# A change to a kernel

A Trainium2 kernel in raw Bass. Each change is traced through the code before it is run; then its result is given, and at the end why.

## The inputs

The reference program's inputs, by name, type and shape:

~~~text
x: float32 [16, 512, 128]
adj: float32 [512, 512]
L0_gnn_alpha_train: float32 [512]
L0_gnn_w: float32 [128, 128]
L0_gnn_d: float32 [128]
L0_gnn_fc_in_w: float32 [128, 128]
L0_gnn_fc_in_b: float32 [128]
L0_ffn_router_w: float32 [8, 128]
L0_ffn_w1: float32 [8, 128, 128]
L0_ffn_b1: float32 [8, 128]
L0_ffn_w2: float32 [8, 128, 128]
L0_ffn_b2: float32 [8, 128]
~~~

## The kernel

This version passes the check below. Parts that the changes do not touch are left out, as marked.

~~~python
import concourse.bass as bass
from concourse import mybir
from contextlib import ExitStack
from math import comb as binomial
FP32 = mybir.dt.float32
F32R = mybir.dt.float32r
I32 = mybir.dt.int32
ALU = mybir.AluOpType
ACT = mybir.ActivationFunctionType
AX = mybir.AxisListType
P = 128
STEPS = 8
DT = 1.0 / STEPS
EPS = 1e-5
BABY = 3
LAG = 5
RING = 6
def build(nc, x, adj, alpha, w, d, fc_w, fc_b, router_w, w1, b1, w2, b2, comb_rows, out):
    B, N, D = x.shape
    E = router_w.shape[0]
    NT = N // P
    GB = 2
    GROUPS = B // GB
    T = NT * GB
# ... lines 25 to 31 stand in the diff
    with ctx:
        def sb(name, shape, dt=FP32):
            return ctx.enter_context(nc.sbuf_tensor(name, shape, dt))
# ... lines 35 to 42 stand in the diff
        ones = sb("ones", [P, P], F32R)
        dclip = sb("dclip", [P, 1])
        LT = sb("LT", [P, BABY, 2, NT, N], F32R)
        M = sb("M", [P, 2, BABY, BABY, D], F32R)
# ... lines 47 to 55 stand in the diff
        xn = sb("xn", [P, NT, GB, D])
        xg = sb("xg", [P, NT, GB, D])
        x0 = sb("x0", [P, NT, GB, D])
        x0s = sb("x0s", [P, 2, NT, GB, D], F32R)
        GT = sb("GT", [P, GB, BABY, 2, N], F32R)
        y1s = GT[:, 1].rearrange("p i s n -> p (i s n)")[:, 0:2 * T * D] \
            .rearrange("p (s t b c) -> p s t b c", s=2, t=NT, b=GB)
        Q = sb("Q", [P, BABY, NT, GB, D])
        y1 = Q[:, 2]
        x1 = Q[:, 0]
        Rp = Q[:, 2].rearrange("p t b c -> p (t b) c")
        scr = sb("scr", [P, 2, K, D])
        SK = scr[:, 0]
        crep = scr[:, 1]
        z = scr[:, 0, 0:T, :].rearrange("p (t b) c -> p t b c", b=GB)
        res = scr[:, 1, 0:T, :].rearrange("p (t b) c -> p t b c", b=GB)
        bn = sb("bn", [P, 2, T, 6])
        mv = sb("mv", [P, 2, 3, T])
        ve = sb("ve", [P, 2, T])
        rstd = sb("rstd", [P, 2, T])
        shift = sb("shift", [P, T])
        zT = sb("zT", [P, 2, GB, N], F32R)
# ... lines 78 to 86 stand in the diff
        Lnat = work[:, 0:4]
        w12_raw = work[:, 0:4].rearrange("p (k r) n -> p k (r n)", k=2).rearrange("p k (e c) -> p k e c", c=D)
        w_raw = work[:, 4, 0:2 * P].rearrange("p (k c) -> p k c", c=P)
        wT = work[:, 4, 2 * P:4 * P].rearrange("p (k c) -> p k c", c=P)
        scs = sb("scs", [P, RING, 2, N], F32R)
        Lns = scs[:, 0:NT, :, :].rearrange("p r s n -> p s r n")
        y2s = scs[:, 0:NT].rearrange("p r s n -> p (r s n)")[:, 0:2 * T * D] \
# ... lines 94 to 101 stand in the diff
            if i % E < 6:
                return GT[:, i // E].rearrange("p i s n -> p (i s) n")[:, i % E, :].bitcast(FP32)
            return Q[:, 1 + i // E].rearrange("p t b c -> p (t b c)").rearrange("p (r n) -> p r n", n=N)[:, i % E - 6, :]
        bank = [ctx.enter_context(nc.psum_tensor(f"bank{i}", [P, 512], FP32)) for i in range(8)]
        rows_in, alpha_in, w_in, fc_in, w12_in, b2_in = (
            sem(n) for n in ("rows_in", "alpha_in", "w_in", "fc_in", "w12_in", "b2_in"))
        adj_in = [sem(f"adj_in{t}") for t in range(NT)]
        adj_scaled = sem("adj_scaled")
        pool_const, pool_own = sem("pool_const"), sem("pool_own")
        rows_t, w_t, cols_ready, sig_exp = sem("rows_t"), sem("w_t"), sem("cols_ready"), sem("sig_exp")
# ... lines 112 to 122 left out
        small_ready, b2_zero = sem("small_ready"), sem("b2_zero")
# ... lines 124 to 130 left out
        x0t_mm, x0t_hi, x0t_lo = sem("x0t_mm"), sem("x0t_hi"), sem("x0t_lo")
        gt_mm, gt_hi, gt_lo = sem("gt_mm"), sem("gt_hi"), sem("gt_lo")
        q_mm, q_ready = sem("q_mm"), sem("q_ready")
        y2_hi, y2_lo = sem("y2_hi"), sem("y2_lo")
        y1_mm, y1_add = sem("y1_mm"), sem("y1_add")
        y1_hi, y1_lo = sem("y1_hi"), sem("y1_lo")
        xq_ready = sem("xq_ready")
        h8_mm, x1_add = sem("h8_mm"), sem("x1_add")
        z_ready, res_ready = sem("z_ready"), sem("res_ready")
        zt_mm, zt_hi, zt_lo = sem("zt_mm"), sem("zt_hi"), sem("zt_lo")
# ... lines 141 to 147 stand in the diff
        sc_hi, down_mm = sem("sc_hi"), sem("down_mm")
        sc_lo = sem("sc_lo")
        yt_copied, ot_mm = sem("yt_copied"), sem("ot_mm")
# ... lines 151 to 157 stand in the diff
        H8_BANK = [4, 5, 6, 7]
        REP_ITEMS = [0, 2, 6, 8, 14]
        REP_BANK, REP_PE = [3, 7], 6
        Z_SCALE, Z_ITEM = 4, 10
        UP_BANK, SUM_BANK = [4, 5, 6], [0, 1]
# ... lines 163 to 175 stand in the diff
            engine.wait_ge(sc_lo, ITEMS * h + i + 1)
        block = ctx.enter_context(nc.Block())
        @block.sync
        def _(sp):
            sp.sem_inc(out_add, 1)
            sp.sem_inc(out_stored, 1)
            sp.dma_start(alpha_rows[:, :], alpha.rearrange("(t p) -> t p", p=P)).then_inc(alpha_in, 16)
            def load_x(g):
                for b in range(GB):
                    sp.dma_start(xn[:, :, b, :], of_group(x_v, g, b)).then_inc(x_in[b], 16)
            def next_x(g):
                sp.wait_ge(x0_ready, g)
                sp.wait_ge(xg_copied, g)
                load_x(g)
            def store(h):
                for b in range(GB):
                    sp.wait_ge(out_add, 1 + GB * h + b + 1)
                    sp.dma_start(of_group(out_v, h, b), outs[:, b, :, :]).then_inc(out_stored, 16)
            for t in range(NT):
                sp.dma_start(Lnat[:, t, :], adj[t * P:(t + 1) * P, :]).then_inc(adj_in[t], 16)
            sp.dma_start(w_raw[:, 0, :], w).then_inc(w_in, 16)
            for k, src in ((D_COL, d), (FB_COL, fc_b)):
                sp.dma_start(rows[k - NT:k - NT + 1, :], src.rearrange("(o p) -> o p", o=1)).then_inc(rows_in, 16)
            for k, src in ((B1_COL, b1), (RT_COL, router_w)):
                sp.dma_start(rows[k - NT:k - NT + E, :], src).then_inc(rows_in, 16)
# ... lines 201 to 225 stand in the diff
                    sp.wait_ge(y1_add, NT * g + NT)
                replicate(h, 2, 2, 0, 6)
                if g is not None:
                    sp.wait_ge(h8_mm, NT * g + NT)
                replicate(h, 3, 6, 1, 0)
                replicate(h, 4, 2, 1, 6)
            next_x(1)
            sp.wait_ge(lnat_summed, 1)
            sp.dma_start(w12_raw[:, 0], w1.rearrange("e c f -> c e f")).then_inc(w12_in, 16)
            sp.dma_start(w12_raw[:, 1], w2.rearrange("e f c -> f e c")).then_inc(w12_in, 16)
            next_x(2)
            with sp.Fori(1, GROUPS - 2) as g:
# ... lines 238 to 245 left out
            sp.wait_ge(out_stored, 1 + 32 * GROUPS)
        @block.gpsimd
        def _(pool):
            nc.gpsimd.memset(ident[:, :], 0.0).then_inc(pool_own, 1)
            pool.wait_ge(pool_own, 1)
            nc.gpsimd.affine_select(out=ident[:, :], in_=ident[:, :], compare_op=ALU.not_equal, fill=1.0,
                                    base=0, pattern=[[-1, P]], channel_multiplier=1).then_inc(pool_const, 1)
            nc.gpsimd.iota(rank_i[:, :, :], pattern=[[0, T], [-1, E]], base=E, channel_multiplier=0)
            nc.gpsimd.memset(b2_raw, 0.0).then_inc(b2_zero, 1)
            nc.gpsimd.memset(nhalf[:, :], -0.5).then_inc(pool_own, 1)
            pool.wait_ge(pool_own, 2)
            nc.gpsimd.tensor_copy(rank[:, :, :], rank_i[:, :, :]).then_inc(pool_const, 1)
            def inverse_root(n, g):
                pool.wait_ge(ln_ve[n], g + 1)
                nc.gpsimd.tensor_tensor(rstd[:, n, :], ve[:, n, :], nhalf[:, :], ALU.pow).then_inc(ln_rstd[n], 1)
                if n == 0:
                    pool.wait_ge(ln_rstd[0], 2 * g + 1)
                    nc.gpsimd.tensor_tensor(shift[:, :], mv[:, 0, 0, :], rstd[:, 0, :], ALU.mult).then_inc(ln_rstd[0], 1)
            def residual(h):
                pool.wait_ge(z_ready, GB * h + GB)
                pool.wait_ge(out_add, 1 + GB * h)
                nc.gpsimd.tensor_tensor(res, x1, z, ALU.add).then_inc(res_ready, 1)
            inverse_root(0, 0)
            def iteration(g, first=False, final=False):
                if not first:
# ... lines 271 to 274 left out
            iteration(0, first=True)
# ... lines 276 to 280 left out
        def _(act):
            def high(dst, src):
                return nc.scalar.activation(dst, src, ACT.Copy)
            act.wait_ge(cols_ready, 1)
            nc.scalar.activation(node[:, 0, :], cols[:, A_COL:A_COL + NT], ACT.Exp, scale=-1.0).then_inc(sig_exp, 1)
            def scale_x0(g):
                act.wait_ge(ln_rstd[0], 2 * g + 2)
                for t in range(T):
# ... lines 289 to 291 left out
            def high_x0(g):
                act.wait_ge(x0_ready, g + 1)
                for b in range(GB):
                    high(x0s[:, 0, :, b], x0[:, :, b]).then_inc(x0_hi, 1)
            def copy_x(g):
                act.wait_ge(x0_ready, g + 1)
                if not (isinstance(g, int) and g == 0):
                    act.wait_ge(xq_ready, g)
                high(xg[:, :, :, :], xn[:, :, :, :]).then_inc(xg_copied, 1)
            def high_x0t(g, banks=X0_BANK):
                for b in range(GB):
                    act.wait_ge(x0t_mm, GB * g + b + 1)
                    high(GT[:, b, 0, 0, :], bank[banks[b]][:, :]).then_inc(x0t_hi, 1)
            def high_gt(g, k, turn):
                act.wait_ge(gt_mm, 2 * GB * g + turn + 1)
                high(GT[:, k // 2, 1 + k % 2, 0, :], bank[GT_BANK[k]][:, :]).then_inc(gt_hi, 1)
            def high_lt(k, tiles=range(NT)):
                for a in tiles:
                    act.wait_ge(lt_mm, NT * k + a + 1)
                    high(LT[:, k, 0, a, :], bank[4 + a][:, :]).then_inc(lt_hi, 1)
            def high_natural(t):
                act.wait_ge(lnat_ready, t + 1)
                high(Lns[:, 0, t], Lnat[:, t, :]).then_inc(lnat_hi, 1)
# ... lines 315 to 334 left out
            high(M[:, 0], SK.rearrange("p (j i) c -> p j i c", i=BABY)).then_inc(m_hi, 1)
            high_lt(2, [1])
            act.wait_ge(w12_in, 32)
            for k in range(2):
                high((w1s, w2s)[k][:, 0], w12_raw[:, k]).then_inc(wsp_hi, 1)
                high_lt(2, [2 + k])
            def copy_sum(h, b):
                act.wait_ge(down_mm, ITEMS * h + E * (b + 1))
                if b:
                    act.wait_ge(ot_mm, GB * h + b)
                high(yT[:, :], bank[SUM_BANK[b]][:, :]).then_inc(yt_copied, 1)
            def high_z(g, b, banks=ZT_BANK):
                act.wait_ge(zt_mm, GB * g + b + 1)
                high(zt_part(0, b), bank[banks[b]][:, :]).then_inc(zt_hi, 1)
            def route_tanh(h):
                act.wait_ge(rt_pre, h + 1)
                nc.scalar.activation(rm[:, 4, :], rm[:, 3, :], ACT.Tanh, scale=0.5).then_inc(rt_tanh, 1)
            def move_zt(h):
# ... lines 353 to 363 stand in the diff
                    act.wait_ge(down_mm, ITEMS * h + i - RING + 1)
                high(scs[:, i % RING, 0, :], scaled[:, i % 3, :]).then_inc(sc_hi, 1)
            def experts(h, g=None, more=False):
                for i in range(ITEMS):
                    act.wait_ge(up_mm, ITEMS * h + i + 1)
                    if i >= 2:
                        act.wait_ge(sc_ready, ITEMS * h + i - 1)
                    e = i % E
                    nc.scalar.activation(hid[:, i % 2, :], bank[UP_BANK[i % 3]][:, :], ACT.Gelu,
                                         bias=cols[:, B1_COL + e:B1_COL + e + 1]).then_inc(gelu_done, 1)
# ... lines 374 to 389 left out
            def iteration(g, first=False, final=False):
                if not first:
                    move_zt(g - 1)
                    high_gt(g, 3, 3)
                for p in range(2):
                    act.wait_ge(q_ready, T * g + NT * (p + 1))
                    high(y2s[:, 0, 2 * p:2 * p + 2], Q[:, 2, 2 * p:2 * p + 2]).then_inc(y2_hi, 1)
                    if p == 0 and not first:
# ... lines 398 to 401 left out
                for t in range(NT):
                    act.wait_ge(y1_add, NT * g + t + 1)
                    high(y1s[:, 0, t], y1[:, t]).then_inc(y1_hi, 1)
                if not final:
                    copy_x(g + 1)
                if first:
# ... lines 408 to 421 left out
            iteration(0, first=True)
# ... lines 423 to 428 left out
        def _(dve):
            v = nc.vector
            def low(dst, src, hi):
                return v.tensor_tensor(dst, src, hi.bitcast(FP32), ALU.subtract)
            def ln_stats(n, g, src, t):
                v.bn_stats(bn[:, n, t, :], src[:, t // GB, t % GB, :]).then_inc(ln_own[n], 1)
            def ln_var(n, g):
                mean_e, mean_o = bn[:, n, :, 1], bn[:, n, :, 4]
                if n == 0 and not (isinstance(g, int) and g == 0):
                    dve.wait_ge(ln_rstd[0], 2 * g)
                dve.wait_ge(ln_own[n], LN_OWN * g + T)
                v.tensor_tensor(mv[:, n, 1, :], mean_e, mean_o, ALU.subtract)
                v.tensor_tensor(mv[:, n, 2, :], bn[:, n, :, 2], bn[:, n, :, 5], ALU.add)
                v.tensor_tensor(mv[:, n, 0, :], mean_e, mean_o, ALU.add).then_inc(ln_own[n], 1)
                dve.wait_ge(ln_own[n], LN_OWN * g + T + 1)
                v.tensor_tensor(mv[:, n, 1, :], mv[:, n, 1, :], mv[:, n, 1, :], ALU.mult)
                v.tensor_scalar(mv[:, n, 0, :], mv[:, n, 0, :], -0.5, None, ALU.mult)
                v.tensor_scalar(mv[:, n, 2, :], mv[:, n, 2, :], 1.0 / D, EPS, ALU.mult, ALU.add).then_inc(ln_own[n], 1)
                dve.wait_ge(ln_own[n], LN_OWN * g + T + 2)
                v.scalar_tensor_tensor(out=ve[:, n, :], in0=mv[:, n, 1, :], scalar=0.25, in1=mv[:, n, 2, :],
                                       op0=ALU.mult, op1=ALU.add).then_inc(ln_ve[n], 1)
# ... lines 450 to 453 left out
            def normalise(n, dst, src, t):
                return v.tensor_scalar(dst[:, t // GB, t % GB, :], src[:, t // GB, t % GB, :],
                                       mv[:, n, 0, t:t + 1], rstd[:, n, t:t + 1], ALU.add, ALU.mult)
            def scale_first_x0():
                dve.wait_ge(ln_rstd[0], 1)
                for t in range(T):
                    last = normalise(0, x0, xn, t)
                last.then_inc(x0_ready, 1)
            def scale_z(g, b, half):
                if b == 0 and half == 0:
                    dve.wait_ge(ln_rstd[1], g + 1)
                for t in (2 * half, 2 * half + 1):
                    last = normalise(1, z, x1, GB * t + b)
                if half == 1:
                    last.then_inc(z_ready, 1)
            own = [0]
            def step(ins):
                own[0] += 1
                ins.then_inc(set_own, 1)
                dve.wait_ge(set_own, own[0])
            def low_lt(k, tiles=range(NT)):
                for a in tiles:
                    dve.wait_ge(lt_hi, NT * k + a + 1)
                    low(LT[:, k, 1, a, :], bank[4 + a][:, :], LT[:, k, 0, a, :]).then_inc(lt_lo, 1)
            def low_x0(g, b):
                dve.wait_ge(x0_hi, GB * g + b + 1)
                low(x0s[:, 1, :, b], x0[:, :, b], x0s[:, 0, :, b]).then_inc(x0_lo, 1)
            def low_x0t(g, b, banks=X0_BANK):
                dve.wait_ge(x0t_hi, GB * g + b + 1)
                low(GT[:, b, 0, 1, :], bank[banks[b]][:, :], GT[:, b, 0, 0, :]).then_inc(x0t_lo, 1)
            def low_gt(g, k, turn):
                dve.wait_ge(gt_hi, 2 * GB * g + turn + 1)
                low(GT[:, k // 2, 1 + k % 2, 1, :], bank[GT_BANK[k]][:, :],
                    GT[:, k // 2, 1 + k % 2, 0, :]).then_inc(gt_lo, 1)
            def power_out(n, first, count, src):
                dve.wait_ge(pow_mm, n)
                v.tensor_copy(Rp[:, first - 1:first - 1 + count, :],
                              src[:, 0:count * P].rearrange("p (k c) -> p k c", c=P)).then_inc(pow_ready, 1)
            dve.wait_ge(rows_t, 1)
            v.tensor_copy(cols[:, 0:NT], bank[0][:, 0:NT]).then_inc(cols_ready, 1)
            dve.wait_ge(sig_exp, 1)
            step(v.tensor_scalar(node[:, 1, :], node[:, 0, :], 1.0, None, ALU.add))
            step(v.reciprocal(node[:, 2, :], node[:, 1, :]))
            v.tensor_scalar(node[:, 3, :], node[:, 2, :], DT * 0.5, None, ALU.mult).then_inc(node_ready, 1)
            step(v.tensor_scalar(node[:, 0, :], node[:, 2, :], -DT * 0.5, 1.0 - DT, ALU.mult, ALU.add))
            dve.wait_ge(pool_const, 1)
            def diagonal(t):
                dve.wait_ge(adj_scaled, t + 1)
                diag = Lnat[:, t, t * P:(t + 1) * P]
                v.scalar_tensor_tensor(out=diag, in0=ident[:, :], scalar=node[:, 0, t:t + 1],
                                       in1=diag, op0=ALU.mult, op1=ALU.add).then_inc(lnat_ready, 1)
            def low_natural(t):
                dve.wait_ge(lnat_hi, t + 1)
                low(Lns[:, 1, t], Lnat[:, t, :], Lns[:, 0, t]).then_inc(lnat_lo, 1)
# ... lines 508 to 513 left out
            dve.wait_ge(rows_t, 2)
            dve.wait_ge(w_t, 1)
            v.tensor_copy(cols[:, NT:], bank[1][:, 2 * P:2 * P + E + 2 + E]).then_inc(cols_ready, 1)
            dve.wait_ge(cols_ready, 2)
            step(v.tensor_scalar(dclip[:, :], cols[:, D_COL:D_COL + 1], 0.0, 1.0, ALU.max, ALU.min))
            v.tensor_copy(wT[:, 0, :], bank[1][:, 0:P])
            v.tensor_scalar(wT[:, 1, :], bank[1][:, 0:P], dclip[:, :], None, ALU.mult).then_inc(wt_ready, 1)
# ... lines 521 to 524 left out
            v.tensor_scalar(Rp[:, 0, :], bank[1][:, P:2 * P], DT, None, ALU.mult).then_inc(pow_ready, 1)
            low_lt(1, [0])
            v.tensor_scalar(ident_dt, ident[:, :], DT, None, ALU.mult)
            v.tensor_scalar(ones[:, :], ident[:, :], 0.0, 1.0, ALU.mult, ALU.add).then_inc(ones_ready, 1)
# ... lines 529 to 531 left out
            for t in range(2):
                v.tensor_reduce(node[:, 4, t:t + 1], Lnat[:, t, :], AX.X, ALU.add)
# ... lines 534 to 537 left out
            for t in range(2, NT):
                last = v.tensor_reduce(node[:, 4, t:t + 1], Lnat[:, t, :], AX.X, ALU.add)
            last.then_inc(lnat_summed, 1)
            power_out(3, 5, 4, bank[1])
            def sum_powers(i):
                for k in range(STEPS - i):
                    last = v.scalar_tensor_tensor(out=SK[:, k, :], in0=Rp[:, i - 1, :], scalar=DT * binomial(k + i, i),
                                                  in1=ident_dt if i == 1 else SK[:, k, :],
                                                  op0=ALU.mult, op1=ALU.add)
                step(last)
            def evacuate_crep(c):
                dve.wait_ge(crep_mm, c + 1)
                for r in range(BABY):
                    k = STEPS - (BABY * c + r)
                    last = v.tensor_scalar(crep[:, k, :], bank[CREP_BANK[c]][:, r * D:(r + 1) * D],
                                           float(binomial(STEPS, k)), None, ALU.mult)
                last.then_inc(crep_ready, 1)
            dve.wait_ge(pow_ready, 4)
            sum_powers(1)
            low_lt(1, [3])
            sum_powers(2)
            low_gt(0, 0, 0)
            low_gt(0, 2, 1)
            for c in range(BABY):
                evacuate_crep(c)
            for b in range(GB):
# ... lines 564 to 572 stand in the diff
                    k = STEPS - (BABY * c + r)
                    src = bank[FR_BANK[c]][:, r * D:(r + 1) * D]
                    if k == STEPS:
                        last = v.tensor_copy(SK[:, k, :], src)
                    else:
                        last = v.scalar_tensor_tensor(out=SK[:, k, :], in0=src, scalar=float(binomial(STEPS, k)),
                                                      in1=ident_dt if k == STEPS - 1 else SK[:, k, :],
                                                      op0=ALU.mult, op1=ALU.add)
                last.then_inc(m_sum, 1)
                if c == 0:
# ... lines 583 to 589 left out
            low(M[:, 1], SK.rearrange("p (j i) c -> p j i c", i=BABY), M[:, 0]).then_inc(m_lo, 1)
            low_lt(2, [1])
            def bias_term(i):
                cj = crep.rearrange("p (j i) c -> p j i c", i=BABY)
                for t in range(NT):
                    last = v.scalar_tensor_tensor(out=bias[:, t], in0=cj[:, :, i, :], scalar=node[:, 3 + i, t:t + 1],
                                                  in1=cj[:, :, 0, :] if i == 1 else bias[:, t],
                                                  op0=ALU.mult, op1=ALU.add)
                step(last)
# ... lines 599 to 601 left out
            dve.wait_ge(v2_mm, 1)
            v.tensor_tensor(v2_diag, bank[V2_BANK][:, :].rearrange("p (t c) -> p t c", c=P),
                            ident[:, :].unsqueeze(1).to_broadcast([P, NT, P]), ALU.mult).then_inc(v2_read, 1)
            dve.wait_ge(v2_read, 1)
            step(v.tensor_reduce(node[:, 5, :], v2_diag, AX.X, ALU.add))
            low_lt(2, [2])
            bias_term(2)
            low_lt(2, [3])
            def low_weights(k):
                dve.wait_ge(wsp_hi, k + 1)
                low((w1s, w2s)[k][:, 1], w12_raw[:, k], (w1s, w2s)[k][:, 0])
            def split_b2():
# ... lines 614 to 621 stand in the diff
                return a.unsqueeze(2).to_broadcast([P, T, 2, E])
            def routed(h, n, ins):
                ins.then_inc(rt_own, 1)
# ... lines 625 to 662 stand in the diff
            def add_out(h, b):
                dve.wait_ge(ot_mm, GB * h + b + 1)
                dve.wait_ge(res_ready, h + 1)
                dve.wait_ge(out_stored, 1 + 32 * h)
                v.tensor_tensor(outs[:, b, :, :], bank[OT_BANK[b]][:, :].rearrange("p (t c) -> p t c", c=D),
                                res[:, :, b, :], ALU.add).then_inc(out_add, 1)
            def scale_item(h, i, by_pe):
                dve.wait_ge(gelu_done, ITEMS * h + i + 1)
                if by_pe:
                    dve.wait_ge(rep_mm, i + 1)
# ... lines 673 to 676 left out
                v.tensor_tensor(scaled[:, i % 3, :], hid[:, i % 2, :], bank[REP_BANK[i % 2]][:, :] if by_pe else rep(i),
                                ALU.mult).then_inc(sc_ready, 1)
            def item_low(h, i):
                dve.wait_ge(sc_hi, ITEMS * h + i + 1)
                low(scs[:, i % RING, 1, :], scaled[:, i % 3, :], scs[:, i % RING, 0, :]).then_inc(sc_lo, 1)
            def experts(h, g=None, more=False):
# ... lines 683 to 701 left out
                elif g is not None:
                    for part in range(4):
                        route_on(g, part)
# ... lines 705 to 709 left out
            def iteration(g, first=False, final=False):
                if not first and not final:
                    for b in range(GB):
                        norm_x_stats(g + 1, b)
                if not first:
                    low_gt(g, 3, 3)
                def low_y2(p):
                    dve.wait_ge(y2_hi, 2 * g + p + 1)
                    low(y2s[:, 1, 2 * p:2 * p + 2], Q[:, 2, 2 * p:2 * p + 2],
                        y2s[:, 0, 2 * p:2 * p + 2]).then_inc(y2_lo, 1)
                if not first:
                    dve.wait_ge(res_ready, g)
                for i in range(T):
                    b, t = q_tile(i)
                    dve.wait_ge(q_mm, T * g + i + 1)
                    src = bank[GT_BANK[i % 4]][:, 0:BABY * D].rearrange("p (j c) -> p j c", c=D)
                    v.tensor_tensor(Q[:, :, t, b, :], src, bias[:, t], ALU.add).then_inc(q_ready, 1)
                    if not first and i < 2:
                        route_on(g - 1, 2 + i)
                    if first and i in (1, 3):
                        low_weights(i // 2)
                    if not first and not final and i == 2:
                        ln_var(0, g + 1)
                    if i == T - 3:
                        low_y2(0)
                    if not final and i == T - 2:
# ... lines 736 to 739 left out
                def low_y1(t):
                    dve.wait_ge(y1_hi, NT * g + t + 1)
                    low(y1s[:, 1, t], y1[:, t], y1s[:, 0, t]).then_inc(y1_lo, 1)
                for t in range(NT):
# ... lines 744 to 746 left out
                    v.tensor_tensor(y1[:, t], bank[Y1_BANK[t]][:, 0:W].rearrange("p (b c) -> p b c", c=D),
                                    Q[:, 1, t], ALU.add).then_inc(y1_add, 1)
# ... lines 749 to 752 left out
                dve.wait_ge(q_ready, T * g + T)
                v.tensor_tensor(Q[:, 0], Q[:, 0], xg[:, :, :, :], ALU.add).then_inc(xq_ready, 1)
# ... lines 755 to 759 left out
                for t in range(NT):
                    dve.wait_ge(h8_mm, NT * g + t + 1)
                    v.tensor_tensor(x1[:, t], bank[H8_BANK[t]][:, 0:W].rearrange("p (b c) -> p b c", c=D),
                                    Q[:, 0, t], ALU.add).then_inc(x1_add, 1)
# ... lines 764 to 766 left out
                if first:
# ... lines 768 to 771 left out
                    for b in range(GB):
                        for half in range(2):
                            scale_z(g, b, half)
# ... lines 775 to 784 left out
            iteration(0, first=True)
# ... lines 786 to 790 left out
        def _(pe):
# ... lines 792 to 804 left out
            def transpose_x0(b, banks=X0_BANK):
                for t in range(NT):
                    last = pe.transpose(bank[banks[b]][:, t * P:(t + 1) * P], x0[:, t, b, :], ident[:, :])
                last.then_inc(x0t_mm, 1)
            def times_powers(dst, left, c):
                first = BABY * c
                if first == 0:
                    pe.matmul(dst[:, 0:D], left, ident[:, :], start=True, stop=True)
                    first = 1
                return pe.matmul(dst[:, (first - BABY * c) * D:BABY * D], left, Rp[:, first - 1:BABY * (c + 1) - 1, :],
                                 start=True, stop=True)
            def power_tile(k, a):
                for t in range(NT):
                    if k == 1 and a == 0:
                        pe.wait_ge(lt_lo, t + 1)
                    c = slice(a * P, (a + 1) * P)
                    last = mm3(bank[4 + a][:, :], Lns[:, 0, t, c], Lns[:, 1, t, c],
                               LT[:, k - 1, 0, t, :], LT[:, k - 1, 1, t, :], t == 0, t == NT - 1)
                last.then_inc(lt_mm, 1)
            pe.wait_ge(pool_const, 1)
            pe.wait_ge(alpha_in, 16)
            pe.transpose(bank[0][:, 0:NT], alpha_rows[:, :], ident[0:NT, 0:NT]).then_inc(rows_t, 1)
            for t in range(NT):
                pe.wait_ge(lnat_ready, t + 1)
                for a in range(NT):
                    last = pe.transpose(bank[4 + a][:, t * P:(t + 1) * P], Lnat[:, t, a * P:(a + 1) * P], ident[:, :])
# ... lines 831 to 838 stand in the diff
            power_tile(1, 0)
            pe.wait_ge(wt_ready, 1)
            pe.matmul(bank[1][:, P:2 * P], wT[:, 1, :], wT[:, 0, :], start=True, stop=True).then_inc(weff_mm, 1)
            power_tile(1, 1)
            pe.wait_ge(pow_ready, 1)
            pe.matmul(bank[3][:, 0:P], Rp[:, 0, :], Rp[:, 0, :], start=True, stop=True).then_inc(pow_mm, 1)
            power_tile(1, 2)
            pe.wait_ge(pow_ready, 2)
            pe.matmul(bank[3][:, 0:2 * P], Rp[:, 1, :], Rp[:, 0:2, :], start=True, stop=True).then_inc(pow_mm, 1)
# ... lines 848 to 858 left out
            for c in range(BABY):
                times_powers(bank[CREP_BANK[c]], cols[:, FB_COL:FB_COL + 1].to_broadcast([P, P]), c).then_inc(crep_mm, 1)
# ... lines 861 to 884 left out
            def horner(src, banks, done, ready, parts):
                for tiles, count in parts:
                    pe.wait_ge(ready, count)
                    for t in range(NT):
                        yield tiles, t
                        for m in tiles:
                            c = slice(t * P, (t + 1) * P)
                            last = mm3(bank[banks[t]][:, 0:W], LT[:, 2, 0, m, c], LT[:, 2, 1, m, c],
                                       src[:, 0, m], src[:, 1, m], m == 0, m == NT - 1)
                        if tiles[-1] == NT - 1:
# ... lines 895 to 912 stand in the diff
                    last = pe.transpose(bank[banks[b]][:, t * P:(t + 1) * P], z[:, t, b, :], ident[:, :])
                last.then_inc(zt_mm, 1)
            def transpose_out(h, b):
                pe.wait_ge(yt_copied, GB * h + b + 1)
                for t in range(NT):
                    last = pe.transpose(bank[OT_BANK[b]][:, t * P:(t + 1) * P], yT[:, t * P:(t + 1) * P], ident[:, :])
                last.then_inc(ot_mm, 1)
# ... lines 920 to 929 stand in the diff
                    if s < ITEMS:
                        b, e = s // E, s % E
                        if s >= 3:
                            pe.wait_ge(gelu_done, ITEMS * h + s - 2)
                        elif g is not None:
                            pe.wait_ge(x1_add, NT * g + s + 1)
                        elif UP_BANK[s] in OT_BANK:
                            pe.wait_ge(out_add, 1 + GB * h)
                        if s == E:
                            pe.wait_ge(zt_moved, h + 1)
# ... lines 940 to 952 stand in the diff
                    if s == ITEMS + 1 and more:
                        pe.wait_ge(gelu_done, ITEMS * h + ITEMS - 2)
                        transpose_x0(1)
                    i = s - LAG
                    if i >= 0:
# ... lines 958 to 964 stand in the diff
                        transpose_out(h, 0)
                        if g is not None:
                            logits(g)
                if more:
                    pe.wait_ge(x0_lo, GB * (g + 1) + GB)
                    pe.wait_ge(out_add, 1 + GB * h + 1)
                    nodes_product(0)
                transpose_out(h, 1)
                if more:
# ... lines 974 to 976 left out
            def iteration(g, first=False, final=False):
                if not first:
# ... lines 979 to 982 left out
                for i in range(T):
                    b, t = q_tile(i)
                    if i in (0, 2):
                        pe.wait_ge(gt_lo, 2 * GB * g + (2 * GB if first else 2 * b + 2))
                    if i >= 4:
                        pe.wait_ge(q_ready, T * g + i - 3)
                    dst = bank[GT_BANK[i % 4]][:, 0:BABY * D]
                    c = slice(t * P, (t + 1) * P)
                    for k in range(BABY):
# ... lines 992 to 999 stand in the diff
                    if tiles[0] == 0:
                        pe.wait_ge(q_ready, T * g + NT + t + 1)
                if not first:
                    pe.wait_ge(ct_high, g)
                for _ in horner(y1s, H8_BANK, h8_mm, y1_lo,
                                [((0,), NT * g + 1), ((1,), NT * g + 2), ((2, 3), NT * g + 4)]):
                    pass
                if first:
                    pe.wait_ge(x0_ready, g + 2)
# ... lines 1009 to 1018 left out
                    pe.wait_ge(small_ready, 1)
# ... lines 1020 to 1022 left out
            iteration(0, first=True)
# ... lines 1024 to 1029 left out
def kernel(**inputs):
# ... lines 1031 to 1041 left out
    E, (B, N) = inputs["L0_ffn_router_w"].shape[0], shape[0:2]
    args.append(nc.dram_tensor("comb_rows", (B // 2, 2, E, N), _mybir.dt.float32, kind="Internal").ap())
# ... lines 1044 to 1047 left out
~~~

## The check

Each version is built for the chip and then run in the instruction-level simulator with its race detector on. The run must end, and the outputs must be finite and agree with the reference within bounds. A version can fail by a data race, a semaphore race, a deadlock, NaN or inf, wrong values, a read of memory that it has not written, or a refusal by the build. The simulator fills memory that was never written with NaN and refuses most reads of bytes that still belong to an earlier tile. The race detector takes semaphore waits and drains, with what follows from them, as order. Queue order serves between TensorE's matmuls and transposes, except in the row-tile case below; on another engine it does not order a compute instruction's write after an earlier compute instruction's read, whatever the distance. It also counts as data races, when nothing orders them, two engines on one PSUM bank and 32-partition quadrant, reads included; two matmuls from different row tiles of one tiling mode into one bank and quadrant; and two Pool instructions in which different Q7 cores both read or both write the same 16 partitions, the cores being counted from each operand's start partition. A wait on an engine's compute instruction covers its earlier compute instructions. Most reads of SBUF or PSUM bytes last written under another tensor's name are refused, padding included.

## Change 1, to the kernel above

~~~diff
--- before.py
+++ after.py
@@ -25,7 +25,8 @@
     ITEMS = GB * E
     W = GB * D
     C = 2 * E
-    V = 5 * E
+    R = 32
+    H = N // 2
     K = STEPS + 1
     assert D == P and K == BABY * BABY and N == 512
     ctx = ExitStack()
@@ -35,8 +36,6 @@
         def sem(name):
             return ctx.enter_context(nc.semaphore(name))
         ident = sb("ident", [P, P])
-        alpha_rows = sb("alpha_rows", [NT, P])
-        rows = sb("rows", [E + 2 + E, P])
         cols = sb("cols", [P, NT + E + 2 + E])
         A_COL, B1_COL, D_COL, FB_COL, RT_COL = 0, NT, NT + E, NT + E + 1, NT + E + 2
         node = sb("node", [P, 6, NT])
@@ -47,9 +46,10 @@
         bias = sb("bias", [P, NT, BABY, D])
         w1s = sb("w1s", [P, 2, E, D], F32R)
         w2s = sb("w2s", [P, 2, E, D], F32R)
-        b2s = sb("b2s", [GB * V, GB, D], F32R)
-        rts = sb("rts", [P, C], F32R)
-        pick = sb("pick", [GB * V, C], F32R)
+        b2s = sb("b2s", [P, GB, 2, D], F32R)
+        rts = sb("rts", [P, 2 * P - R], F32R)
+        quarters = sb("quarters", [P, GB, 2])
+        pick = sb("pick", [P, 2, E], F32R)
         rank_i = sb("rank_i", [P, T, E], I32)
         rank = sb("rank", [P, T, E])
         nhalf = sb("nhalf", [P, T])
@@ -78,9 +78,10 @@
         zT_next = sb("zT_next", [P, 2, N], F32R)
         rt = sb("rt", [P, 6, T, E])
         rm = sb("rm", [P, 10, T])
-        cc = sb("cc", [P, T, 5, E])
-        combT = sb("combT", [GB * V, N], F32R)
-        comb_out = sb("comb_out", [GB * V, N])
+        lgT = sb("lgT", [P, T, R])
+        cc = sb("cc", [P, T, 4, E])
+        combT = sb("combT", [P, H], F32R)
+        comb_out = sb("comb_out", [P, H])
         work = sb("work", [P, 5, N])
         hid = work[:, 0:2]
         scaled = work[:, 2:5]
@@ -94,8 +95,11 @@
             .rearrange("p (s t b c) -> p s t b c", s=2, t=NT, b=GB)
         yT = sb("yT", [P, N])
         outs = sb("outs", [P, GB, NT, D])
-        b2_raw = yT[0:GB * V, :].rearrange("p (s b c) -> p s b c", s=2, c=D)
-        b2_high = outs[0:GB * V, 0, 0:GB, :]
+        alpha_rows = outs[0:NT, 0, 3, :]
+        rows = outs[0:E + 2 + E, 0, 1, :]
+        b2_raw = yT[:, 0:2 * D].rearrange("p (s c) -> p s c", c=D)
+        b2_high = outs[:, 0, 0, :]
+        b2_top = outs[:, 0, 1, :]
         ident_dt = outs[:, 0, GB, :]
         v2_diag = outs[:, 1]
         def rep(i):
@@ -141,7 +145,7 @@
         zt_moved = sem("zt_moved")
         lg_mm, rt_own, rt_pre, rt_tanh, comb_ready = (sem(n) for n in ("lg_mm", "rt_own", "rt_pre", "rt_tanh", "comb_ready"))
         rep_mm = sem("rep_mm")
-        ct_mm, ct_copied, ct_high = sem("ct_mm"), sem("ct_copied"), sem("ct_high")
+        ct_high = sem("ct_high")
         comb_stored = sem("comb_stored")
         rep_in = [sem(f"rep_in{k}") for k in range(5)]
         up_mm, gelu_done, sc_ready = sem("up_mm"), sem("gelu_done"), sem("sc_ready")
@@ -151,7 +155,7 @@
         out_add = sem("out_add")
         out_stored = sem("out_stored")
         LN_OWN = T + 2
-        RT_OWN = 15
+        RT_OWN = 17
         MASKED = -3.0e38
         GT_BANK = [2, 3, 0, 1]
         Y1_BANK = [2, 3, 0, 1]
@@ -163,13 +167,15 @@
         X0_BANK, X0_SETUP = [0, 5], [6, 7]
         CREP_BANK, FR_BANK, V2_BANK = [1, 2, 3], [2, 0, 7], 2
         ZT_FIRST = [7, 6]
-        ZT_BANK, OT_BANK, LG_BANK, CT_BANK = [7, 3], [2, 6], 7, 7
+        ZT_BANK, OT_BANK, LG_BANK = [7, 3], [2, 6], 7
         x_v = x.rearrange("(g b) (t p) c -> g b p t c", b=GB, p=P)
         out_v = out.rearrange("(g b) (t p) c -> g b p t c", b=GB, p=P)
         def of_group(v, g, b):
             return v[bass.ds(g, 1), b, :, :, :].rearrange("o p t c -> p (o t) c")
         def q_tile(i):
             return (i // 2) % GB, 2 * (i // 4) + i % 2
+        def quarter(b, half):
+            return R * (2 * b + half)
         def zt_part(s, b):
             return zT_next[:, s, :] if b == GB - 1 else zT[:, s, b, :]
         def wait_low(engine, h, i):
@@ -201,25 +207,26 @@
             load_x(0)
             sp.dma_start(w_raw[:, 1, :], fc_w).then_inc(fc_in, 16)
             sp.wait_ge(b2_zero, 1)
-            for b in range(GB):
-                for k in range(4):
-                    r = b * V + k * E
-                    sp.dma_start(b2_raw[r:r + E, k // 2, b, :], b2).then_inc(b2_in, 16)
+            for r in range(0, P, R):
+                for k in range(3):
+                    sp.dma_start(b2_raw[r + k * E:r + (k + 1) * E, k // 2, :], b2).then_inc(b2_in, 16)
             def replicate(h, k, count, b, e):
                 first = rep(b * E + e)
                 dst = bass.AP(first.tensor, first.offset, [list(first.ap[0]), [N, count], [1, N]])
                 src = comb_rows[bass.ds(h, 1), b, e:e + count, :].rearrange("o e n -> (o e) n").partition_broadcast(P)
                 sp.dma_start(dst, src).then_inc(rep_in[k], 16)
             def expert_weights(h, g=None):
-                sp.wait_ge(ct_copied, h + 1)
+                sp.wait_ge(comb_ready, h + 1)
                 for b in range(GB):
-                    sp.dma_start(comb_rows[bass.ds(h, 1), b, :, :].rearrange("o e n -> (o e) n"),
-                                 comb_out[b * V + 4 * E:(b + 1) * V, :]).then_inc(comb_stored, 16)
+                    for half in range(2):
+                        last = quarter(b, half) + R
+                        sp.dma_start(comb_rows[bass.ds(h, 1), b, :, half * H:(half + 1) * H].rearrange("o e n -> (o e) n"),
+                                     comb_out[last - E:last, :]).then_inc(comb_stored, 16)
                 if g is not None:
                     sp.wait_ge(q_ready, T * g + T)
                 else:
                     sp.wait_ge(sc_ready, ITEMS * h)
-                sp.wait_ge(comb_stored, 32 * h + 32)
+                sp.wait_ge(comb_stored, 64 * h + 64)
                 if g is not None:
                     replicate(h, 0, 2, 0, 0)
                     replicate(h, 1, 4, 0, 2)
@@ -353,11 +360,8 @@
                 act.wait_ge(zt_lo, GB * h + GB)
                 high(zT[:, :, GB - 1, :], zT_next[:, :, :]).then_inc(zt_moved, 1)
             def copy_comb(h):
-                act.wait_ge(ct_mm, h + 1)
-                if not (isinstance(h, int) and h == 0):
-                    act.wait_ge(comb_stored, 32 * h)
-                high(comb_out[:, :], bank[CT_BANK][0:GB * V, :]).then_inc(ct_copied, 1)
-                high(combT[:, :], bank[CT_BANK][0:GB * V, :]).then_inc(ct_high, 1)
+                act.wait_ge(comb_ready, h + 1)
+                high(combT[:, :], comb_out[:, :]).then_inc(ct_high, 1)
             def item_high(h, i):
                 act.wait_ge(sc_ready, ITEMS * h + i + 1)
                 if i >= RING:
@@ -564,9 +568,14 @@
                 low_x0t(0, b, X0_SETUP)
             for i in range(3, STEPS):
                 sum_powers(i)
-            v.tensor_copy(pick[:, :], ident[0:GB * V, 0:C])
-            step(v.tensor_copy(rts[:, 0:E], cols[:, RT_COL:RT_COL + E]))
-            low(rts[:, E:C], cols[:, RT_COL:RT_COL + E], rts[:, 0:E])
+            both = ident[:, 0:2 * R].rearrange("p (k r) -> p k r", r=R)
+            v.tensor_tensor(pick[:, :, :], both[:, :, 0:E], both[:, :, E:2 * E], ALU.add)
+            v.tensor_reduce(quarters[:, :, :], ident[:, :].rearrange("p (b h r) -> p b h r", b=GB, r=R), AX.X, ALU.add)
+            first = P - R
+            v.tensor_scalar(rts[:, 0:first], ident[:, 0:first], 0.0, None, ALU.mult)
+            v.tensor_scalar(rts[:, first + C:], ident[:, C:], 0.0, None, ALU.mult)
+            step(v.tensor_copy(rts[:, first:first + E], cols[:, RT_COL:RT_COL + E]))
+            low(rts[:, first + E:first + C], cols[:, RT_COL:RT_COL + E], rts[:, first:first + E])
             for c in range(BABY):
                 dve.wait_ge(fr_mm, c + 1)
                 for r in range(BABY):
@@ -614,8 +623,12 @@
                 dve.wait_ge(b2_in, 16 * 4 * GB)
                 step(v.tensor_copy(b2_high.bitcast(F32R), b2_raw[:, 1]))
                 step(v.tensor_tensor(b2_high, b2_raw[:, 1], b2_high, ALU.subtract))
-                step(v.tensor_copy(b2s[:, :, :], b2_raw[:, 0]))
-                v.tensor_tensor(b2s[:, :, :], b2s[:, :, :].bitcast(FP32), b2_high, ALU.add).then_inc(small_ready, 1)
+                step(v.tensor_copy(b2_top.bitcast(F32R), b2_raw[:, 0]))
+                step(v.tensor_tensor(b2_top, b2_top, b2_high, ALU.add))
+                for b in range(GB):
+                    for half in range(2):
+                        last = v.tensor_scalar(b2s[:, b, half, :], b2_top, quarters[:, b, half:half + 1], None, ALU.mult)
+                last.then_inc(small_ready, 1)
             def per_token(k):
                 return rm[:, k, :].unsqueeze(2).to_broadcast([P, T, E])
             def twice(a):
@@ -625,38 +638,41 @@
                 dve.wait_ge(rt_own, RT_OWN * h + n)
             def route_start(h):
                 dve.wait_ge(lg_mm, h + 1)
-                lg = bank[LG_BANK][:, 0:T * C].rearrange("p (t s e) -> p t e s", s=2, e=E)
-                routed(h, 1, v.tensor_reduce(rt[:, 2], lg, AX.X, ALU.add))
-                routed(h, 2, v.tensor_reduce(rm[:, 0, :], rt[:, 2], AX.X, ALU.max))
-                routed(h, 3, v.tensor_tensor(rt[:, 0], rt[:, 2], per_token(0), ALU.subtract))
+                routed(h, 1, v.transpose(lgT[:, :, :].rearrange("p t r -> p (t r)"), bank[LG_BANK][:, 0:H]))
+                lg = lgT[:, :, 0:C].rearrange("p t (s e) -> p t e s", s=2)
+                routed(h, 2, v.tensor_reduce(rt[:, 2], lg, AX.X, ALU.add))
+                routed(h, 3, v.tensor_reduce(rm[:, 0, :], rt[:, 2], AX.X, ALU.max))
+                routed(h, 4, v.tensor_tensor(rt[:, 0], rt[:, 2], per_token(0), ALU.subtract))
             def route_on(h, part):
                 if part == 0:
-                    routed(h, 4, v.scalar_tensor_tensor(out=rt[:, 5], in0=rt[:, 0], scalar=0.0, in1=rank[:, :, :],
+                    routed(h, 5, v.scalar_tensor_tensor(out=rt[:, 5], in0=rt[:, 0], scalar=0.0, in1=rank[:, :, :],
                                                         op0=ALU.is_equal, op1=ALU.mult))
-                    routed(h, 5, v.tensor_reduce(rm[:, 1, :], rt[:, 5], AX.X, ALU.max))
-                    routed(h, 6, v.tensor_tensor(rt[:, 3], rt[:, 5], per_token(1), ALU.is_equal))
-                    routed(h, 7, v.scalar_tensor_tensor(out=rt[:, 1], in0=rt[:, 3], scalar=MASKED, in1=rt[:, 0],
+                    routed(h, 6, v.tensor_reduce(rm[:, 1, :], rt[:, 5], AX.X, ALU.max))
+                    routed(h, 7, v.tensor_tensor(rt[:, 3], rt[:, 5], per_token(1), ALU.is_equal))
+                    routed(h, 8, v.scalar_tensor_tensor(out=rt[:, 1], in0=rt[:, 3], scalar=MASKED, in1=rt[:, 0],
                                                         op0=ALU.mult, op1=ALU.add))
                     v.tensor_reduce(rm[:, 3, :], rt[:, 1], AX.X, ALU.max).then_inc(rt_pre, 1)
                 elif part == 1:
                     dve.wait_ge(rt_pre, h + 1)
-                    routed(h, 8, v.tensor_tensor(rt[:, 2], rt[:, 1], per_token(3), ALU.subtract))
-                    routed(h, 9, v.scalar_tensor_tensor(out=rt[:, 5], in0=rt[:, 2], scalar=0.0, in1=rank[:, :, :],
+                    routed(h, 9, v.tensor_tensor(rt[:, 2], rt[:, 1], per_token(3), ALU.subtract))
+                    routed(h, 10, v.scalar_tensor_tensor(out=rt[:, 5], in0=rt[:, 2], scalar=0.0, in1=rank[:, :, :],
                                                         op0=ALU.is_equal, op1=ALU.mult))
-                    routed(h, 10, v.tensor_reduce(rm[:, 2, :], rt[:, 5], AX.X, ALU.max))
+                    routed(h, 11, v.tensor_reduce(rm[:, 2, :], rt[:, 5], AX.X, ALU.max))
                     v.tensor_tensor(rt[:, 4], rt[:, 5], per_token(2), ALU.is_equal).then_inc(rt_own, 1)
                 elif part == 2:
                     dve.wait_ge(rt_tanh, h + 1)
                     v.tensor_scalar(rm[:, 5, :], rm[:, 4, :], -0.5, 0.5, ALU.mult, ALU.add)
-                    routed(h, 12, v.tensor_scalar(rm[:, 6, :], rm[:, 4, :], 0.5, 0.5, ALU.mult, ALU.add))
+                    routed(h, 13, v.tensor_scalar(rm[:, 6, :], rm[:, 4, :], 0.5, 0.5, ALU.mult, ALU.add))
                     v.tensor_tensor(rt[:, 0], rt[:, 3], per_token(5), ALU.mult)
-                    routed(h, 13, v.tensor_tensor(rt[:, 5], rt[:, 4], per_token(6), ALU.mult))
+                    routed(h, 14, v.tensor_tensor(rt[:, 5], rt[:, 4], per_token(6), ALU.mult))
                 else:
-                    routed(h, 14, v.tensor_tensor(rt[:, 4], rt[:, 0], rt[:, 5], ALU.add))
-                    routed(h, 15, v.tensor_copy(cc[:, :, 0:4:2, :].bitcast(F32R), twice(rt[:, 4])))
-                    v.tensor_copy(cc[:, :, 4, :], rt[:, 4])
-                    v.tensor_tensor(cc[:, :, 1:4:2, :], twice(rt[:, 4]), cc[:, :, 0:4:2, :],
-                                    ALU.subtract).then_inc(comb_ready, 1)
+                    routed(h, 15, v.tensor_tensor(cc[:, :, 3, :], rt[:, 0], rt[:, 5], ALU.add))
+                    routed(h, 16, v.tensor_copy(cc[:, :, 0:4:2, :].bitcast(F32R), twice(cc[:, :, 3, :])))
+                    routed(h, 17, v.tensor_tensor(cc[:, :, 1, :], cc[:, :, 3, :], cc[:, :, 0, :], ALU.subtract))
+                    if not (isinstance(h, int) and h == 0):
+                        dve.wait_ge(comb_stored, 64 * h)
+                        dve.wait_ge(ct_high, h)
+                    v.transpose(comb_out[:, :], cc[:, :, :, :].rearrange("p t k e -> p (t k e)")).then_inc(comb_ready, 1)
             def low_z(g, b, banks=ZT_BANK):
                 dve.wait_ge(zt_hi, GB * g + b + 1)
                 low(zt_part(1, b), bank[banks[b]][:, :], zt_part(0, b)).then_inc(zt_lo, 1)
@@ -831,8 +847,8 @@
                     if t == NT - 1:
                         last.then_inc(lt_mm, 1)
             pe.wait_ge(rows_in, 64)
-            R = E + 2 + E
-            pe.transpose(bank[1][:, 2 * P:2 * P + R], rows[:, :], ident[0:R, 0:R]).then_inc(rows_t, 1)
+            rows_used = E + 2 + E
+            pe.transpose(bank[1][:, 2 * P:2 * P + rows_used], rows[:, :], ident[0:rows_used, 0:rows_used]).then_inc(rows_t, 1)
             pe.wait_ge(w_in, 16)
             pe.transpose(bank[1][:, 0:P], w_raw[:, 0, :], ident[:, :]).then_inc(w_t, 1)
             pe.wait_ge(lnat_lo, NT)
@@ -895,18 +911,14 @@
                             last.then_inc(done, 1)
             def logits(h):
                 pe.wait_ge(zt_lo, GB * h + GB)
-                for t in range(T):
-                    for s in range(2):
-                        c = slice((t // GB) * P, (t // GB + 1) * P)
-                        last = pe.matmul(bank[LG_BANK][:, t * C:(t + 1) * C], zt_part(s, t % GB)[:, c], rts[:, :],
-                                         start=(s == 0), stop=(s == 1))
+                for b in range(GB):
+                    for half in range(2):
+                        first = P - R - quarter(b, half)
+                        for s in range(2):
+                            last = pe.matmul(bank[LG_BANK][:, 0:H], rts[:, first:first + P],
+                                             zt_part(s, b)[:, half * H:(half + 1) * H],
+                                             start=(b + half + s == 0), stop=(b + half + s == 3))
                 last.then_inc(lg_mm, 1)
-            def transpose_comb(h):
-                pe.wait_ge(comb_ready, h + 1)
-                for t in range(NT):
-                    last = pe.transpose(bank[CT_BANK][0:GB * V, t * P:(t + 1) * P],
-                                        cc[:, t * GB:(t + 1) * GB, :, :].rearrange("p b k e -> p (b k e)"), ident[:, :])
-                last.then_inc(ct_mm, 1)
             def transpose_z(g, b, banks=ZT_BANK):
                 pe.wait_ge(z_ready, GB * g + b + 1)
                 for t in range(NT):
@@ -920,10 +932,9 @@
             def replicate(h, i):
                 if i >= 2:
                     pe.wait_ge(sc_ready, ITEMS * h + i - 1)
-                for part in range(2):
-                    r = part * E + i
-                    last = pe.matmul(bank[REP_BANK[i % 2]][:, :], pick[:, r:r + 1].to_broadcast([GB * V, P]), combT[:, :],
-                                     start=part == 0, stop=part == 1)
+                for half in range(2):
+                    last = pe.matmul(bank[REP_BANK[i % 2]][:, half * H:(half + 1) * H],
+                                     pick[:, half, i:i + 1].to_broadcast([P, P]), combT[:, :], start=True, stop=True)
                 last.then_inc(rep_mm, 1)
             def experts(h, g=None, more=False):
                 for s in range(ITEMS + LAG):
@@ -940,13 +951,10 @@
                         mm3(bank[UP_BANK[s % 3]][:, :], w1s[:, 0, e, :], w1s[:, 1, e, :],
                             zT[:, 0, b, :], zT[:, 1, b, :], True, True).then_inc(up_mm, 1)
                         if s == 1 and g is None:
-                            transpose_comb(h)
                             pe.wait_ge(ct_high, h + 1)
                             replicate(h, 0)
                         if 1 <= s < REP_PE and g is None:
                             replicate(h, s)
-                        if e == LAG - 1:
-                            pe.matmul(bank[SUM_BANK[b]][:, :], b2s[:, b, :], combT[:, :], start=True, stop=False)
                     if s == ITEMS and more:
                         pe.wait_ge(x0_ready, g + 2)
                         transpose_x0(0)
@@ -958,7 +966,11 @@
                         b, e = i // E, i % E
                         wait_low(pe, h, i)
                         mm3(bank[SUM_BANK[b]][:, :], w2s[:, 0, e, :], w2s[:, 1, e, :],
-                            scs[:, i % RING, 0, :], scs[:, i % RING, 1, :], False, e == E - 1).then_inc(down_mm, 1)
+                            scs[:, i % RING, 0, :], scs[:, i % RING, 1, :], e == 0, e == E - 1).then_inc(down_mm, 1)
+                        if e == 0:
+                            for half in range(2):
+                                pe.matmul(bank[SUM_BANK[b]][:, half * H:(half + 1) * H], b2s[:, b, half, :], combT[:, :],
+                                          start=False, stop=False)
                     if s in (Z_ITEM, Z_ITEM + 1) and g is not None:
                         transpose_z(g, s - Z_ITEM)
                     if s == ITEMS - 1:
@@ -992,8 +1004,6 @@
                         last = mm3(dst, GT[:, b, k, 0, c], GT[:, b, k, 1, c], M[:, 0, :, k, :], M[:, 1, :, k, :],
                                    k == 0, k == BABY - 1)
                     last.then_inc(q_mm, 1)
-                    if i == NT - 1 and not first:
-                        transpose_comb(g - 1)
                 if first:
                     pe.wait_ge(lt_lo, BABY * NT)
                 for tiles, t in horner(y2s, Y1_BANK, y1_mm, y2_lo, [((0, 1), 2 * g + 1), ((2, 3), 2 * g + 2)]):
~~~

### Trace

1. The diff, hunk by hunk.
- Constants: V goes; R = 32, H = 256.
- Buffers: `alpha_rows` and `rows` become slices of `outs`. `b2s`, `rts`, `pick`, `combT` and `comb_out` are reshaped; `quarters` and `lgT` are new; `cc` has 4 kinds; `b2_raw` spans 128 partitions; `b2_top` is new.
- Semaphores: `ct_mm` and `ct_copied` go; RT_OWN goes from 15 to 17; CT_BANK goes.
- SP: b2 loads are regrouped; `expert_weights` waits on `comb_ready` and issues four stores.
- ACT: `copy_comb` reads SBUF.
- DVE: `pick`, `quarters` and `rts` setup, the `split_b2` tail, routing through `v.transpose`.
- PE: logits in four blocks, `transpose_comb` removed, replicate in halves, the b2 product moved after the first down product.

2. Sizes. `rep` has six slots of GT and then `i % E - 6` in Q, and 4 * E fills R = 32, so E = 8, C = 16, T = 8, ITEMS = 16. `cc` holds 8*4*8 = 256 = H elements and `lgT` holds 8*32 = 256. Both DVE transposes are therefore [128, 256] to [128, 256], in 32 by 32 blocks, fp32. The source in bank 7 is a PSUM read by DVE, which the Trainium skill (PSUM — Partial Sum Buffer) allows. Shapes agree.

3. `rts`: 224 columns. Zeros go to 0:96 and to 112:224 (112 columns, matching `ident[:, C:]`); high to 96:104, low to 104:112. For quarters 0, 32, 64, 96 the slice starts at 96, 64, 32, 0, so the nonzero outputs are rows 0:16, 32:48, 64:80, 96:112. `start` holds only at b=half=s=0 and `stop` only at sum 3, which is the eighth matmul. Each quarter adds zeros to the others. All 128 rows are written, so no NaN arises.

4. Transposed layout: `lgT[32q + r, j, c]` is logit c of token 32j + r in quarter q. The return transpose puts kind k, expert e at row 32q + 8k + e. The stores take rows `last - E:last`, kind 3, the full fp32 weights. `pick[:, half, i]` has ones at rows 32*half + i and 32*half + 8 + i, high plus low, for b = 0; it is used for items below 6 only. Values agree.

5. `rt_own` count: 4 in start, 5 to 8 in part 0, 9 to 11 and a bare 12 in part 1, 13 and 14 in part 2, 15 to 17 in part 3. The total is 17 = RT_OWN. The unrenumbered increment in part 1 is covered by the wait for 13.

6. Is `comb_out` overwritten while read? The DVE waits `comb_stored, 64 * h` and `ct_high, h`; each h adds four stores of 16, so 64 is the total. SP waits 64 * h + 64. At h = 0, 1 and the last, each is a full total. Closed.

7. Is `combT` overwritten under the PE? The last read in h is `b2s` with i = 8, at s = 13. The next `comb_ready` follows part 3, which follows `q_mm` waits of the next iteration, behind those reads on the PE. The reader side has `pe.wait_ge(ct_high, h + 1)` for h = 0 without g, or `pe.wait_ge(ct_high, g)` before the H8 product. That second wait also guards bank 7 against the DVE read of logits, as `ct_high` follows `comb_ready`.

8. SUM bank: the e = 0 product now starts the bank over all 512 columns, then two b2 matmuls add on halves without start, and e = 1..7 add. Only one group is open in the bank. `b2s` is masked by `quarters`, so each half takes its own 32 rows; rows 24:32 of `b2_top` are zero from the memset. Closed.

9. `outs` aliases: `alpha_rows` is plane 3 rows 0:4, `rows` is plane 1 rows 0:18, `ident_dt` is plane 2. `b2_top` overwrites `rows` only after `dve.wait_ge(rows_t, 2)`, which marks the PE's read done. The bytes are under the same tensor name. `b2_raw` in `yT` is zeroed on all partitions before `b2_zero`, and SP waits for that.

10. Increments on `b2_in`. The loop is `for r in range(0, P, R)`, giving r = 0, 32, 64, 96, with `for k in range(3)` inside: 12 DMAs, each `.then_inc(b2_in, 16)`, total 192. The old loops gave 2 * 4 = 8 DMAs, total 128. The wait is a context line left alone: `dve.wait_ge(b2_in, 16 * 4 * GB)`, that is 128. Does 128 cover all twelve? It does not. In issue order the eighth DMA is r = 64, k = 1; left over are r = 64, k = 2 (rows 80:88 of slot 1) and r = 96, k = 0, 1, 2 (rows 96:104, 104:112, 112:120).

11. Could another order close the gap? The DMAs are issued back to back with no wait among them. The Trainium skill (DMA: Bandwidth & Descriptors) states that completion is not FIFO per issuing engine and that DMAs sharing one semaphore can fill a wait between them. Any 128 of the 192 increments can satisfy this wait, even parts of several DMAs. No printed line waits for 192. The DVE next reads all of `b2_raw[:, 1]` over 128 partitions, then `b2_raw[:, 0]`. Time of arrival is no order for the detector.

12. Which class does this take? The wait itself is one that different increments can meet. The unordered read of `b2_raw` follows one instruction later and would be the data race if the wait were taken as fixed to the first eight. The ambiguity lies at the wait, before any read. Elsewhere the printed code gives concurrent loads separate semaphores (`adj_in`, `x_in`, `rep_in`) or waits for the full total (`rows_in` 64 of four, `w12_in` 32 of two).

13. Weighing: the layout, routing counts, `comb_stored` counts and accumulation flags hold. The fault is certain on every schedule: 192 incremented against 128 awaited. The forecast is a semaphore race on `b2_in`, with a data race on `b2_raw` as the second reading.

Verdict before the run: it fails with a semaphore race (chance of passing: 4 in 100).

### Result

The version failed with a semaphore race.

~~~text
SemaphoreRace: DVE (I-1165) waits for semaphore $105 b2_in >= 128, which can be met by SP (I-68) (incremented it to 16), SP (I-69) (incremented it to 32), SP (I-70) (incremented it to 48), SP (I-71) (incremented it to 64), SP (I-72) (incremented it to 80), SP (I-73) (incremented it to 96), SP (I-74) (incremented it to 112), SP (I-75) (incremented it to 128) and also by SP (I-72) (incremented it to 80), SP (I-73) (incremented it to 96), SP (I-74) (incremented it to 112), SP (I-75) (incremented it to 128), SP (I-76) (incremented it to 144), SP (I-77) (incremented it to 160), SP (I-78) (incremented it to 176), SP (I-79) (incremented it to 192): on hardware the wait may pass after either.
~~~

## Trying a fix

Step 10 found it: SP (I-68) to (I-79) are the twelve b2 loads, the last bringing `b2_in` to 192, while DVE (I-1165) still waits for 128. The wait must count all twelve. The other changed totals, such as 64 on `comb_stored`, already match.

~~~diff
--- before.py
+++ after.py
@@ -621,5 +621,5 @@
                 low((w1s, w2s)[k][:, 1], w12_raw[:, k], (w1s, w2s)[k][:, 0])
             def split_b2():
-                dve.wait_ge(b2_in, 16 * 4 * GB)
+                dve.wait_ge(b2_in, 16 * 3 * (P // R))
                 step(v.tensor_copy(b2_high.bitcast(F32R), b2_raw[:, 1]))
                 step(v.tensor_tensor(b2_high, b2_raw[:, 1], b2_high, ALU.subtract))
~~~

With P // R = 4 the wait asks for 16 * 3 * 4 = 192, exactly what the twelve loads add, so one set of increments meets it and every row of `b2_raw` has landed before DVE reads it. No deadlock is added, since SP needs only `b2_zero` to issue the loads. The remaining risk is a fault hidden behind this one, in the left-out call sites or in the new routing transposes, bank groups or masked bias rows; the printed orders and counts appear sound. Chance of passing: 88 in 100.

The patched version passed the check.

The run confirms that a wait for 192 on `b2_in` removes the semaphore race and that no second fault lay behind it in the simulator; the patched version was not run on a chip. The patch cures the fault and adds no more order than needed, since DVE reads rows that all twelve loads fill. It gives up no part of the change. The printed lines show no other place to mend.

## Why change 1 failed

A wait must not be one that different increments can meet: the message gives that rule. Among these twelve loads, an increment beyond the awaited count is safe only when it is ordered after the wait or after the increments that the wait counted, and the last four loads are ordered after neither. Before the change the eight loads added up to just the awaited 128, so the wait named all of them.

A chip could be harmed: even in issue order four loads are uncovered, and `v.tensor_copy(b2_high.bitcast(F32R), b2_raw[:, 1])` could read rows still zero from the memset. The loads are issued early, so a bad read may be rare.

The trace in hindsight. The verdict was right, and by the real cause: steps 10 and 11 decide it, and they hold.

Step 7 is false in "which follows `q_mm` waits of the next iteration". The printed branch in DVE `experts`, `elif g is not None:` with `for part in range(4): route_on(g, part)`, runs part 3 with no next iteration before it. What closes that case is `lg_mm`: `logits(g)` is issued at s = 15, after the b2 product at s = 13 on the PE, and `route_start` waits for it. The conclusion on `combT` survives, though the lines around that branch are left out.

Step 7 also misplaces `pe.wait_ge(ct_high, h + 1)` in "for h = 0 without g". The weights of h = 0 are finished by `route_on(g - 1, 2 + i)` in iteration 1, and `pe.wait_ge(ct_high, g)` there covers them. The form without g likely fits the last group, which has no next g; the calls themselves are left out.

The data race on `b2_raw` named in steps 12 and 13 is absent from the patched version. That pass also bears out the conclusions of steps 6, 8 and 9 in the simulator.

To carry over. When a change alters how many increments a semaphore gets, recount them (here twelve DMAs times 16) and compare with every wait on it, including waits in context lines that the diff leaves alone. A wait below the total is sound where the later increments are ordered after the wait or after the increments it counts.
